# A change to a kernel

A Trainium2 kernel in raw Bass. Each change is traced through the code before it is run; then its result is given, and at the end why.

## The inputs

From the reference program:

~~~python
kernel_name = 'mk_adj_preln_d2_adj_r2_103d2d'
_drawn_inputs = setup_inputs
def setup_inputs(seed: int=0):
    np.random.seed(seed)
    _w = jnp.asarray
    def _rec_inputs():
        import jax
        import jax.numpy as jnp
        _gk = jax.random.key(seed)
        x = -0.000929 + 1 * jax.random.normal(jax.random.fold_in(_gk, 1), (4096, 128), jnp.float32)
        _w = (1.0 + jnp.arange(4096, dtype=jnp.float32)) ** (-0.5)
        _w = _w / _w.mean()
        _pij = jnp.clip(0.000976562 * _w[:, None] * _w[None, :], 0.0, 1.0)
        _a = jax.random.uniform(jax.random.fold_in(_gk, 2), (4096, 4096)) < _pij
        _a = jnp.logical_or(_a, jnp.eye(4096, dtype=bool))
        _af = _a.astype(jnp.float32)
        adj = _af
        return (x, adj)
    x, adj = _rec_inputs()
    def _L0_gnn_setup():
        import jax, jax.numpy as jnp
        import numpy as np
        N = 4096
        D = 128
        EDGE_P = 0.005
        key = jax.random.key(seed)
        kx, ka, kb = jax.random.split(key, 3)
        x = jax.random.normal(kx, (N, D), dtype=jnp.float32)
        adj = (jax.random.uniform(ka, (N, N)) < EDGE_P).astype(jnp.float32)
        adj = jnp.maximum(adj, jnp.eye(N, dtype=jnp.float32))
        beta = jax.random.uniform(kb, (1,), dtype=jnp.float32)
        return {'x': x, 'adj': adj, 'beta': beta}
    _L0_gnn_all = _L0_gnn_setup()
    _L0_gnn_in = {k: v for k, v in _L0_gnn_all.items() if k in ('beta',)}
    del _L0_gnn_all
    def _L1_gnn_setup():
        import jax, jax.numpy as jnp
        import numpy as np
        key = jax.random.key(seed)
        k1, k2, k3, k4 = jax.random.split(key, 4)
        n, in_dim, out_dim = (8192, 128, 128)
        h = jax.random.normal(k1, (n, in_dim), dtype=jnp.float32)
        adj = jax.random.uniform(k2, (n, n), dtype=jnp.float32)
        W_self = jax.random.normal(k3, (in_dim, out_dim), dtype=jnp.float32) * (1.0 / np.sqrt(in_dim))
        W_neigh = jax.random.normal(k4, (in_dim, out_dim), dtype=jnp.float32) * (1.0 / np.sqrt(in_dim))
        return {'h': h, 'adj': adj, 'W_self': W_self, 'W_neigh': W_neigh}
    _L1_gnn_all = _L1_gnn_setup()
    _L1_gnn_in = {k: v for k, v in _L1_gnn_all.items() if k in ('W_self', 'W_neigh')}
    del _L1_gnn_all
    return {'x': x, 'adj': adj, 'L0_gnn_beta': _L0_gnn_in['beta'], 'L1_gnn_W_self': _L1_gnn_in['W_self'], 'L1_gnn_W_neigh': _L1_gnn_in['W_neigh']}
def setup_inputs(seed=0):
    import zlib
    import numpy as np
    out = dict(_drawn_inputs(seed))
    spreads = {}
    factors = {}
    for name, (base, spread) in spreads.items():
        noise = np.random.default_rng([zlib.crc32(name.encode()), seed]).standard_normal(out[name].shape)
        drawn = base * np.exp(spread * noise) if base else spread * noise
        out[name] = jnp.asarray(drawn.astype(out[name].dtype))
    for name, factor in factors.items():
        out[name] = (out[name] * factor).astype(out[name].dtype)
    return out
~~~

## The kernel

This version passes the check below. Parts that the changes do not touch are left out, as marked.

~~~python
import concourse.bass as bass
from concourse import mybir
from contextlib import ExitStack
def gnn_program(nc, x_in, adj_in, beta_in, w_self_in, w_neigh_in, out):
    fp32, fp16, fp8 = mybir.dt.float32, mybir.dt.float16, mybir.dt.float8e4
    u8, i32 = mybir.dt.uint8, mybir.dt.int32
    ALU, ACT = mybir.AluOpType, mybir.ActivationFunctionType
    N, D = x_in.shape
    P = 128
    T = N // P
    ROWS = 512
    TPS = ROWS // P
    NS = N // ROWS
    PAIR, _, _ = pair_order(N)
    NP = len(PAIR)
    FAR = [k for k in range(NP) if PAIR[k][2]]
    NT = len(FAR)
    FAR_BEFORE = [sum(m < k for m in FAR) for k in range(NP + 1)]
    FIRST = [min(k for k in range(NP) if PAIR[k][0] == s) for s in range(NS)] + [NP]
    TILE = 2 * ROWS
    AW = 130
    WS = 32.0
    HS = 256.0
    E_BITS = 14
    LN2 = 0.6931471805599453
    EPS = 1e-5
    EPS_COS = 1e-7
    INV_PLAIN = 2.01 ** -0.5
    FACTOR_MAX = 2.0 ** 23
    FP8_ONE = 0x38
    TW = 2 * D + 1
    XP = 4
    TX = T // XP
    LEAD = 3
    x_v = x_in.rearrange("(t p) d -> p t d", p=P)
    out_v = out.rearrange("(t p) d -> p t d", p=P)
    inv_row = nc.dram_tensor("inverse_norms", [N], fp32, kind="Internal").ap()
    ctx = ExitStack()
    with ctx:
        def sb(name, shape, dt):
            return ctx.enter_context(nc.sbuf_tensor(name, shape, dt))
        def sem(name):
            return ctx.enter_context(nc.semaphore(name))
# ... lines 44 to 51 left out
        x_again = sb("x_again", [P, ROWS], fp32)
        ident = sb("ident", [P, P], fp32)[:, :]
        inv_eps = sb("inv_eps", [P, T], fp32)[:, :]
        small = sb("small", [P, 100], fp32)
        mean_h = sb("mean_h", [P, D], fp32)
        ps = ctx.enter_context(nc.psum_tensor("ps", [P, 8, 512], fp32))
        adj_t = adj_tb[:, :].bitcast(fp8)
        word16, near16, far16 = [b[:, :].bitcast(fp16) for b in (word, near, far)]
        room = [0] * NS
        def early(g, count):
            at = g * T * ROWS + 8 * ROWS + room[g]
            room[g] += 4 * count
            assert room[g] <= (T - 8) * ROWS
            return adj_t[:, at:at + 4 * count].bitcast(fp32)
# ... lines 66 to 68 left out
        mv = early(7, T * 2)
        var_e, rstd, scale_h, bias_h, norm2, norm2_g, rnorm, rnorm_s = [early(7, T) for _ in range(8)]
        ones_w = early(6, P)
        h_sum = early(6, TPS * D)
        def h_rows(a, b):
            half, lo = h_half[a * 2 // T], a * 2 // T * (T // 2)
            return half[:, (a - lo) * D:(b - lo) * D]
# ... lines 76 to 78 left out
        def by_tile(ap):
            return ap.rearrange("p (t d) -> p t d", d=D)
# ... lines 81 to 106 left out
        den_s = small[:, 16:20]
        rden = small[:, 20:24]
        stats2 = small[:, 48:48 + 6 * TPS]
        mv2 = small[:, 72:72 + 2 * TPS]
        ne_p = small[:, 80:84]
        def mean2(s):
            return small[:, 84 + s % 2 * TPS:84 + (s % 2 + 1) * TPS]
        def var2(s):
            return small[:, 92 + s % 2 * TPS:92 + (s % 2 + 1) * TPS]
        x_v3 = x_sb[:, :].rearrange("p (t a) -> p t a", a=AW)
        def x_row(t):
            return x_sb[:, t * AW:t * AW + D]
        def unit_hi(t, tiles):
# ... lines 120 to 124 left out
        def h2_rows(a, b):
            return unit_t[:, :].bitcast(fp32)[:, a * D:b * D]
        def near_adj(k):
            s, p, _ = PAIR[k]
            at = (s * T + 2 * p) * ROWS
            return slice(at, at + TILE)
# ... lines 131 to 136 left out
        def agg_bank(g):
            return 4 * ((g + 1) % 2)
        def post_bank(g):
            return agg_bank(g) if g < NS - 1 else agg_bank(g + 1)
        def out_bank(g, t):
            return post_bank(g) + (3 if g == NS - 1 and t == TPS - 1 else 2)
        def transpose_bank(g):
            return 4 + g if g < 4 else (2, 3, 0, 1)[g - 4]
        def tab(t, lo=0, hi=TW):
            return table[:, t * TW + lo:t * TW + hi]
        tab_v = table[:, :].rearrange("p (t w) -> p t w", w=TW)
        mv2_v = mv2.rearrange("p (t c) -> p t c", c=2)
        def acc_bank(s, b):
            return (2 if s == NS - 1 else 0) + b
        def acc(s, t, lo=0, hi=D + 1):
            return ps[:, acc_bank(s, t // 2), (t % 2) * AW + lo:(t % 2) * AW + hi]
        FAR_ACC, TURN = 2, 3
        def far_acc(c, lo=0, hi=D + 1):
            return ps[:, FAR_ACC, c * AW + lo:c * AW + hi]
        def two_rows(bank):
            return ps[:, bank, 0:2 * AW].rearrange("p (t a) -> p t a", a=AW)[:, :, 0:D + 1]
        def score(k, c):
            return ps[:, 5 + (2 * k + c) % 3, :]
        def turned(k, c):
            return ps[:, TURN + c, :]
        def ring(buffer, k, c=0, chunks=2):
            at = k % 2 * TILE + c * ROWS
            return buffer[:, at:at + chunks * ROWS]
        def half(buffer16, k, c, t, part, tiles=1):
            at = 2 * (k % 2 * TILE + c * ROWS + t * P) + part
            return buffer16[:, at:at + 2 * tiles * P].rearrange("p (n two) -> p n two", two=2)[:, :, 0] if part == 0 else \
                buffer16[:, at - 1:at - 1 + 2 * tiles * P].rearrange("p (n two) -> p n two", two=2)[:, :, 1]
        HIGH, LOW = 1, 0
# ... lines 170 to 175 left out
        s_out = sem("out_stored")
        s_ident = sem("ident_ready")
        s_first = sem("constants_ready")
        s_mean = sem("mean_copied")
        s_hsum = sem("h_partial_sum")
        s_step = sem("dve_step")
        s_var = sem("variance_ready")
        s_rstd = sem("rstd_ready")
        s_scales = sem("scales_ready")
        s_h = sem("h_ready")
# ... lines 186 to 193 left out
        s_ulo = sem("unit_lo_ready")
# ... lines 195 to 206 left out
        s_spill = sem("far_rows_added")
        s_evac = sem("acc_bank_evacuated")
        s_x2 = sem("attention_added")
        s_mixed = sem("rows_mixed")
        s_var2 = sem("variance2_ready")
        s_pool2 = sem("pool_step2")
        s_rs2 = sem("scales2_ready")
# ... lines 214 to 233 left out
        def _(sp):
# ... lines 235 to 261 left out
            for g in range(NS - 1):
                sp.wait_ge(s_res, g + 1)
                sp.dma_start(out_v[:, g * TPS:(g + 1) * TPS, :], x_v3[:, g * TPS:(g + 1) * TPS, 0:D]).then_inc(s_out, 16)
            for a, b in ((T - TPS, T - 1), (T - 1, T)):
                sp.wait_ge(s_res, NS + 1 + b - (T - 1))
                sp.dma_start(out_v[:, a:b, :], x_v3[:, a:b, 0:D]).then_inc(s_out, 16)
            sp.wait_ge(s_out, 16 * (NS + 1))
        @block.gpsimd
        def _(pool):
            pool.memset(c_scale, HS).then_inc(s_first, 1)
            pool.memset(c_minus, -1.0).then_inc(s_first, 1)
            pool.memset(neg_half, -0.5).then_inc(s_first, 1)
            pool.memset(ident, 0.0).then_inc(s_ident, 1)
            pool.memset(ones_w, 1.0).then_inc(s_first, 1)
            pool.memset(tab_v[:, :, 2 * D:TW], 1.0).then_inc(s_first, 1)
            pool.wait_ge(s_ident, 1)
            pool.affine_select(out=ident, in_=ident, compare_op=ALU.not_equal, fill=1.0, base=0,
                               pattern=[[-1, P]], channel_multiplier=1).then_inc(s_ident, 1)
            pool.wait_ge(s_first, 3)
            def low_parts(g):
                a, b = g * TPS, (g + 1) * TPS
                pool.wait_ge(s_hh, g + 1)
                pool.tensor_tensor(tab_v[:, a:b, 0:D], by_tile(h_rows(a, b)), tab_v[:, a:b, D:2 * D], ALU.subtract
                                   ).then_inc(s_tab, 1)
            def inverse_std(i):
                part = slice(i * TX, (i + 1) * TX)
                pool.wait_ge(s_var, i + 1)
                pool.tensor_tensor(rstd[:, part], var_e[:, part], neg_half, ALU.pow).then_inc(s_rstd, 1)
            def inverse_norm(i):
                part = slice(i * TX, (i + 1) * TX)
                pool.wait_ge(s_norm2, i + 1)
                pool.tensor_tensor(rnorm[:, part], norm2_g[:, part], neg_half, ALU.pow).then_inc(s_rnorm, 1)
            def scaled_inverse_norm(i):
                pool.wait_ge(s_rnorm, i + 1)
                pool.tensor_scalar(rnorm_s[:, i * TX:(i + 1) * TX], rnorm[:, i * TX:(i + 1) * TX], HS, None, ALU.mult
                                   ).then_inc(s_rnorm_s, 1)
            def convert(k):
                slot = k % 2
                pool.wait_ge(s_near_in[slot], (k // 2 + 1) * 16)
                pool.tensor_scalar(adj_tb[:, near_adj(k)], stage[:, slot * TILE:(slot + 1) * TILE], FP8_ONE, 0.0,
                                   ALU.mult, ALU.add).then_inc(s_adjd, 1)
            def mask_near(k):
                pool.wait_ge(s_elo, 2 * (k + 1))
                pool.wait_ge(s_adjd, k + 1)
                if k >= 2:
                    pool.wait_ge(s_pvd, k - 1)
                pool.tensor_tensor(ring(near, k), ring(word, k), adj_t[:, near_adj(k)], ALU.mult).then_inc(s_near, 1)
            inverse_std(0)
            convert(0)
            inverse_std(1)
            convert(1)
            inverse_std(2)
            inverse_norm(0)
            scaled_inverse_norm(0)
# ... lines 316 to 322 left out
                inverse_norm(i)
                if i == 2:
                    scaled_inverse_norm(2)
            convert(2)
            low_parts(0)
            pool.wait_ge(s_max, 1)
            pool.tensor_reduce(out=max_inv_all[0:1, :], in_=max_inv, axis=mybir.AxisListType.C, op=ALU.max
                               ).then_inc(s_max, 1)
            pool.wait_ge(s_max, 2)
            pool.tensor_scalar(small_norm[0:1, :], max_inv_all[0:1, :], INV_PLAIN / HS, None, ALU.is_gt
                               ).then_inc(s_flag, 1)
            def second_low(g):
                a, b = g * TPS, (g + 1) * TPS
                pool.wait_ge(s_hh2, g + 1)
                pool.tensor_tensor(tab_v[:, a:b, 0:D], by_tile(h2_rows(a, b)), tab_v[:, a:b, D:2 * D], ALU.subtract
                                   ).then_inc(s_tab2, 1)
            def scales_of_x2(s):
                var, mean = var2(s), mean2(s)
                at = s * 3
                pool.wait_ge(s_var2, s + 1)
                pool.tensor_tensor(var, var, neg_half[:, 0:TPS], ALU.pow).then_inc(s_pool2, 1)
                pool.wait_ge(s_pool2, at + 1)
                pool.tensor_tensor(var, var, c_scale, ALU.mult).then_inc(s_pool2, 1)
                pool.wait_ge(s_pool2, at + 2)
                pool.tensor_tensor(mean, mean, var, ALU.mult).then_inc(s_pool2, 1)
                pool.wait_ge(s_pool2, at + 3)
                pool.tensor_tensor(mean, mean, c_minus, ALU.mult).then_inc(s_rs2, 1)
            for k in range(NP):
                s, at = PAIR[k][0], k - FIRST[PAIR[k][0]]
                mask_near(k)
                if k + LEAD < NP:
                    convert(k + LEAD)
                if s == 0 and k % 2 == 0 and k // 2 + 1 < NS:
                    low_parts(k // 2 + 1)
                if 1 <= s <= 6 and at == 4 - s // 6:
                    scales_of_x2(s - 1)
                if 1 <= s <= 5 and at == 7 - s // 5 * 2:
                    second_low(s - 1)
            second_low(5)
            scales_of_x2(6)
            scales_of_x2(7)
# ... lines 364 to 371 left out
        def _(act):
            act.preload_act_table(ACT.Exp)
            def unit_high(g):
                act.wait_ge(s_tp, g + 1)
                act.activation(unit_hi(g * TPS, TPS), ps[:, transpose_bank(g), :], ACT.Copy).then_inc(s_uhi, 1)
            for i in range(XP):
                act.wait_ge(s_scales, i + 1)
                for t in range(i * TX, (i + 1) * TX):
                    act.activation(h_rows(t, t + 1), x_row(t), ACT.Relu, bias=bias_h[:, t:t + 1], scale=scale_h[:, t:t + 1]
                                   ).then_inc(s_h, 1)
            act.wait_ge(s_h, T)
            for i, g in enumerate((1, 5)):
                act.wait_ge(s_rnorm_s, i + 1)
                for t in range(g * TPS, (g + 1) * TPS):
                    act.activation(u_rows(t, t + 1), h_rows(t, t + 1), ACT.Copy, scale=rnorm_s[:, t:t + 1]
                                   ).then_inc(s_unit_a, 1)
            def table_high(g):
                a, b = g * TPS, (g + 1) * TPS
                act.activation(tab_v[:, a:b, D:2 * D], by_tile(h_rows(a, b)), ACT.Copy).then_inc(s_hh, 1)
            for g in range(0, NS, 2):
                if g == 6:
                    act.wait_ge(s_flag, 1)
                    any_small = act.value_load(small_norm[0:1, :], min_val=0, max_val=1)
                unit_high(g)
                unit_high(g + 1)
                if g == 0:
                    for tg in range(4):
                        table_high(tg)
            def convert(k):
                m = FAR_BEFORE[k]
                slot = 2 + m % 2
                act.wait_ge(s_far_in[m % 2], (m // 2 + 1) * 16)
                if k == FIRST[2]:
                    act.wait_ge(s_tab, NS)
                    act.wait_ge(s_mean, 1)
                act.activation(far_adj(k, adj_tb), stage[:, slot * TILE:(slot + 1) * TILE].rearrange("p (t c) -> p t c", t=TPS),
                               ACT.Copy, scale=float(FP8_ONE)).then_inc(s_adjt, 1)
            def load_inverse_norms(k):
                s = PAIR[k][0]
                for c in range(2):
                    act.dma_start(ring(word, k, c, 1), inv_row[s * ROWS:(s + 1) * ROWS].partition_broadcast(P)
                                  ).then_inc(s_inv, 16)
            def exps(k, general):
                if k >= 2:
                    act.wait_ge(s_near, k - 1)
# ... lines 417 to 423 left out
                    act.wait_ge(s_scores, 2 * k + c + 1)
                    act.activation(half(word16, k, c, 0, HIGH, TPS), score(k, c), ACT.Exp, bias=exp_bias, scale=exp_scale)
                    act.activation(score(k, c), score(k, c), ACT.Exp, bias=exp_bias, scale=exp_scale).then_inc(s_exp, 1)
            def second_h(s):
                act.wait_ge(s_rs2, s + 1)
                for i in range(TPS):
                    t = s * TPS + i
                    act.activation(h2_rows(t, t + 1), x_row(t), ACT.Relu, bias=mean2(s)[:, i:i + 1], scale=var2(s)[:, i:i + 1]
                                   ).then_inc(s_h2, 1)
            def second_high(s):
                a, b = s * TPS, (s + 1) * TPS
                act.wait_ge(s_h2, b)
                act.activation(tab_v[:, a:b, D:2 * D], by_tile(h2_rows(a, b)), ACT.Copy).then_inc(s_hh2, 1)
            def all_exps(general):
                for k in range(NP):
                    s, at = PAIR[k][0], k - FIRST[PAIR[k][0]]
                    exps(k, general)
                    if k + 2 < NP and PAIR[k + 2][2]:
                        convert(k + 2)
                    if s == 0 and k < 4:
                        table_high(4 + k)
                    if 1 <= s <= 5 and at == 6 - s // 5:
                        second_h(s - 1)
                        second_high(s - 1)
            with act.If(any_small < 1):
                all_exps(False)
            with act.If(any_small > 0):
# ... lines 451 to 472 left out
        def _(dve):
            steps = [0]
            def then(ins):
                steps[0] += 1
                ins.then_inc(s_step, 1)
                dve.wait_ge(s_step, steps[0])
            mv_v = mv.rearrange("p (t c) -> p t c", c=2)
            def variances(i):
                dve.wait_ge(s_x[i], 16)
                for t in range(i * TX, (i + 1) * TX):
                    last = dve.bn_stats(stats[:, t * 6:(t + 1) * 6], x_row(t))
                then(last)
                for t in range(i * TX, (i + 1) * TX):
                    last = dve.bn_aggr(mv[:, t * 2:(t + 1) * 2], stats[:, t * 6:(t + 1) * 6])
                then(last)
                dve.tensor_scalar(var_e[:, i * TX:(i + 1) * TX], mv_v[:, i * TX:(i + 1) * TX, 1], EPS, None,
                                  ALU.add).then_inc(s_var, 1)
            def scales(i):
                part = slice(i * TX, (i + 1) * TX)
# ... lines 492 to 504 left out
            def units(i, tiles=TX):
                dve.wait_ge(s_rnorm, i + 1)
                for t in range(i * TX, i * TX + tiles):
                    dve.tensor_scalar(u_rows(t, t + 1), h_rows(t, t + 1), rnorm[:, t:t + 1], HS,
                                      ALU.mult, ALU.mult).then_inc(s_unit, 1)
            def unit_low(g):
                dve.wait_ge(s_uhi, g + 1)
                dve.tensor_tensor(unit_lo(g * TPS, TPS), ps[:, transpose_bank(g), :], unit_hi(g * TPS, TPS), ALU.subtract
                                  ).then_inc(s_ulo, 1)
# ... lines 514 to 534 left out
            units(2, TPS)
            unit_low(0)
            units(3)
            dve.tensor_reduce(out=max_inv, in_=rnorm, axis=mybir.AxisListType.X, op=ALU.max).then_inc(s_max, 1)
            unit_low(1)
            unit_low(2)
            unit_low(3)
# ... lines 542 to 545 left out
            def step_of(ins):
                steps[0] += 1
                ins.then_inc(s_step, 1)
                return steps[0]
            def evacuate(s):
                dve.wait_ge(s_pvd, FIRST[s + 1])
                if s == 0:
                    dve.tensor_scalar(mean_h[:, :], ps[:, 0, 3 * D:4 * D], 1.0 / (HS * N), None, ALU.mult
                                      ).then_inc(s_mean, 1)
                for b in range(2):
                    rows = x_v3[:, s * TPS + 2 * b:s * TPS + 2 * b + 2, 0:D + 1]
                    if s == 0:
                        dve.tensor_copy(rows, two_rows(acc_bank(s, b))).then_inc(s_evac, 1)
                    else:
                        dve.wait_ge(s_spill, FAR_BEFORE[FIRST[s]])
                        dve.tensor_tensor(rows, two_rows(acc_bank(s, b)), rows, ALU.add).then_inc(s_evac, 1)
            def new_rows(s):
                dve.wait_ge(s_evac, 2 * (s + 1))
                then(dve.tensor_scalar(den_s, x_v3[:, s * TPS:(s + 1) * TPS, D], HS, 1e-30, ALU.mult, ALU.max))
                then(dve.reciprocal(rden, den_s))
                dve.tensor_scalar(ne_p, den_s, 1e-30, 1.0, ALU.is_le, ALU.mult)
                dve.wait_ge(s_xr, 16 * (s + 1))
                for t in range(TPS):
                    row = x_row(s * TPS + t)
                    last = dve.scalar_tensor_tensor(row, row, rden[:, t:t + 1], x_again[:, t * D:(t + 1) * D], ALU.mult, ALU.add)
                last.then_inc(s_x2, 1)
                dve.wait_ge(s_x2, s + 1)
                dve.wait_ge(s_mean, 1)
                for t in range(TPS):
                    row = x_row(s * TPS + t)
                    last = dve.scalar_tensor_tensor(row, mean_h[:, :], ne_p[:, t:t + 1], row, ALU.mult, ALU.add)
                last.then_inc(s_mixed, 1)
            def row_stats(s):
                dve.wait_ge(s_mixed, s + 1)
                for t in range(TPS):
                    done = step_of(dve.bn_stats(stats2[:, 6 * t:6 * (t + 1)], x_row(s * TPS + t)))
                return done
            def row_scales(s, done):
                dve.wait_ge(s_step, done)
                for t in range(TPS):
                    done = step_of(dve.bn_aggr(mv2[:, 2 * t:2 * (t + 1)], stats2[:, 6 * t:6 * (t + 1)]))
                if s >= 2:
                    dve.wait_ge(s_h2, (s - 1) * TPS)
                dve.wait_ge(s_step, done)
                then(dve.tensor_copy(mean2(s), mv2_v[:, :, 0]))
                dve.tensor_scalar(var2(s), mv2_v[:, :, 1], EPS, None, ALU.add).then_inc(s_var2, 1)
            def scale_scores(k, c):
                p, f = PAIR[k][1], ring(word, k, c, 1)
                at = 3 * (2 * k + c)
                dve.wait_ge(s_inv, 32 * (k + 1))
                dve.wait_ge(s_scores, 2 * k + c + 1)
                dve.tensor_scalar(f, f, inv_eps[:, 2 * p + c:2 * p + c + 1], 1.0, ALU.mult, ALU.add).then_inc(s_factor, 1)
                dve.wait_ge(s_factor, at + 1)
                dve.tensor_scalar(f, f, FACTOR_MAX, None, ALU.min).then_inc(s_factor, 1)
                dve.wait_ge(s_factor, at + 2)
                dve.reciprocal(f, f).then_inc(s_factor, 1)
                dve.wait_ge(s_factor, at + 3)
                dve.tensor_tensor(score(k, c), score(k, c), f, ALU.mult).then_inc(s_scaled, 1)
            def low_part(k, c):
                dve.wait_ge(s_exp, 2 * k + c + 1)
                dve.tensor_tensor(half(word16, k, c, 0, LOW, TPS), score(k, c), half(word16, k, c, 0, HIGH, TPS), ALU.subtract
                                  ).then_inc(s_elo, 1)
            def words(k, general):
                if general:
                    scale_scores(k, 0)
                    scale_scores(k, 1)
                low_part(k, 0)
                low_part(k, 1)
            def mask_far(k):
                m = FAR_BEFORE[k]
                dve.wait_ge(s_turn, m + 1)
                dve.wait_ge(s_adjt, m + 1)
                if m >= 2:
                    dve.wait_ge(s_pvt, m - 1)
                dve.tensor_tensor(
                    ring(far, m).rearrange("p (c t n) -> p c t n", c=2, t=TPS),
                    ps[:, TURN:TURN + 2, :].rearrange("p c (t n) -> p c t n", t=TPS),
                    far_adj(k, adj_t).rearrange("p t (c n) -> p c t n", c=2), ALU.mult).then_inc(s_far, 1)
            def spill(k):
                s, p, _ = PAIR[k]
                rows = x_v3[:, 2 * p:2 * p + 2, 0:D + 1]
                dve.wait_ge(s_pvt, FAR_BEFORE[k] + 1)
                if s == 0:
                    dve.tensor_copy(rows, two_rows(FAR_ACC)).then_inc(s_spill, 1)
                else:
                    if k == FIRST[s]:
                        dve.wait_ge(s_spill, FAR_BEFORE[k])
                    dve.tensor_tensor(rows, two_rows(FAR_ACC), rows, ALU.add).then_inc(s_spill, 1)
            def partial_sum(i):
                a, b = i * T // TPS, (i + 1) * T // TPS
                dve.tensor_reduce(out=h_sum[:, i * D:(i + 1) * D], in_=h_rows(a, b).rearrange("p (t d) -> p d t", d=D),
                                  axis=mybir.AxisListType.X, op=ALU.add).then_inc(s_hsum, 1)
            def attention(general):
                words(0, general)
                words(1, general)
                for k in range(NP):
                    s, at = PAIR[k][0], k - FIRST[PAIR[k][0]]
                    if s >= 1 and at == 0:
                        evacuate(s - 1)
                    if k + 1 < NP and PAIR[k + 1][2]:
                        mask_far(k + 1)
                    if k + 2 < NP:
                        words(k + 2, general)
                    if PAIR[k][2]:
                        spill(k)
                    if s == 0 and 3 <= k < 3 + TPS:
                        partial_sum(k - 3)
                    if s >= 1 and at == 0:
                        new_rows(s - 1)
                    if s >= 1 and at == 1:
                        done = row_stats(s - 1)
                    if s >= 1 and at == 2:
                        row_scales(s - 1, done)
                row_scales(NS - 2, done)
                evacuate(NS - 1)
                new_rows(NS - 1)
                done = row_stats(NS - 1)
                row_scales(NS - 1, done)
# ... lines 664 to 667 left out
            with dve.If(any_small > 0):
                dve.wait_ge(s_rnorm, XP)
                dve.tensor_scalar(inv_eps[:, 0:T], rnorm, EPS_COS * HS * HS, None, ALU.mult).then_inc(s_inv_eps, 1)
                dve.wait_ge(s_inv_eps, 1)
                attention(True)
# ... lines 673 to 675 left out
            def result(g, cols, products):
                dve.wait_ge(s_post_m, products)
                bank = out_bank(g, cols.start // D)
                rows = x_v3[:, g * TPS + cols.start // D:g * TPS + cols.stop // D, 0:D]
                dve.scalar_tensor_tensor(rows, ps[:, bank, cols].rearrange("p (t d) -> p t d", d=D), 1.0 / (HS * WS), rows,
                                         ALU.mult, ALU.add).then_inc(s_res, 1)
# ... lines 682 to 700 left out
            for t in range(TPS):
# ... lines 702 to 711 left out
                then(dve.tensor_copy(neigh_p[:, own], neigh[:, own]))
                dve.tensor_tensor(neigh_p[:, low], neigh[:, own], neigh_p[:, own], ALU.subtract).then_inc(s_neigh, 1)
                if t == 1:
                    result(g - 1, slice(0, ROWS), g)
# ... lines 716 to 718 left out
            result(g, slice(3 * D, 4 * D), g + 3)
        @block.tensor
        def _(pe):
            pe.wait_ge(s_ident, 2)
            def unit_transpose(g):
                if g == 0:
                    pe.wait_ge(s_unit_p, TPS)
                elif g in (1, 5):
                    pe.wait_ge(s_unit_a, TPS if g == 1 else 2 * TPS)
                else:
                    pe.wait_ge(s_unit, (g - 1 if g < 5 else g - 2) * TPS)
                for t in range(TPS):
                    last = pe.transpose(ps[:, transpose_bank(g), t * P:(t + 1) * P], u_rows(g * TPS + t, g * TPS + t + 1), ident)
                last.then_inc(s_tp, 1)
            def score_product(k, c, i):
                s, p, _ = PAIR[k]
                q = 2 * k + c
                if i == 0 and q >= 3:
                    pe.wait_ge(s_elo, q - 2)
                j = unit_lo(2 * p + c, 1) if i == 0 else unit_hi(2 * p + c, 1)
                rows = unit_lo(s * TPS, TPS) if i == 1 else unit_hi(s * TPS, TPS)
                ins = pe.matmul(score(k, c), j, rows, start=i == 0, stop=i == 2)
                if i == 2:
                    ins.then_inc(s_scores, 1)
            def turn(k, c, t):
                m = FAR_BEFORE[k]
                if c == 0 and t == 0 and m >= 1:
                    pe.wait_ge(s_far, m)
                if t == 0:
                    pe.wait_ge(s_elo, 2 * k + c + 1)
                ins = pe.transpose(turned(k, c)[:, t * P:(t + 1) * P], ring(word, k, c, 1)[:, t * P:(t + 1) * P], ident)
                if c == 1 and t == TPS - 1:
                    ins.then_inc(s_turn, 1)
            def scores_and_turns(k, n):
                new, flip = k < NP, n < NP and PAIR[n][2]
                for i in range(8):
                    if new and i < 6:
                        score_product(k, i // 3, i % 3)
                    if flip:
                        turn(n, i // TPS, i % TPS)
            def attend_far(k):
                s, p, _ = PAIR[k]
                m = FAR_BEFORE[k]
                pe.wait_ge(s_far, m + 1)
                if m >= 1:
                    pe.wait_ge(s_spill, m)
                for c in range(2):
                    for t in range(TPS):
                        rows = s * TPS + t
                        high, low = half(far16, m, c, t, HIGH), half(far16, m, c, t, LOW)
                        pe.matmul(far_acc(c), high, tab(rows, D, TW), start=c == 0 and t == 0, stop=False,
                                  skip_group_check=True)
                        pe.matmul(far_acc(c, 0, D), high, tab(rows, 0, D), start=False, stop=False, skip_group_check=True)
                        last = pe.matmul(far_acc(c), low, tab(rows, D, TW), start=False, stop=t == TPS - 1,
                                         skip_group_check=True)
                last.then_inc(s_pvt, 1)
            def attend_near(k):
                s, p, _ = PAIR[k]
                first, end = k == FIRST[s], k == FIRST[s + 1] - 1
                if s == 0 and k % 2 == 0:
                    pe.wait_ge(s_tab, k // 2 + 1)
                if first and s == NS - 1:
                    pe.wait_ge(s_spill, NT)
                    pe.wait_ge(s_far, NT)
                elif first and s >= 1:
                    pe.wait_ge(s_evac, 2 * s)
                pe.wait_ge(s_near, k + 1)
                for c in range(2):
                    for t in range(TPS):
                        rows = 2 * p + c
                        high, low = half(near16, k, c, t, HIGH), half(near16, k, c, t, LOW)
                        pe.matmul(acc(s, t), high, tab(rows, D, TW), start=first and c == 0 and t % 2 == 0, stop=False,
                                  skip_group_check=True)
                        pe.matmul(acc(s, t, 0, D), high, tab(rows, 0, D), start=False, stop=False, skip_group_check=True)
                        last = pe.matmul(acc(s, t), low, tab(rows, D, TW), start=False, stop=end and c == 1,
                                         skip_group_check=True)
                last.then_inc(s_pvd, 1)
            def mean_products():
                pe.wait_ge(s_hsum, TPS)
                for i in range(TPS):
                    pe.matmul(ps[:, 0, 3 * D:4 * D], ones_w, h_sum[:, i * D:(i + 1) * D], start=False, stop=False,
                              skip_group_check=True)
            for g in range(NS):
                unit_transpose(g)
            pe.wait_ge(s_ulo, NS)
            pe.wait_ge(s_first, 5)
            scores_and_turns(0, NP)
            scores_and_turns(1, NP)
            for k in range(NP):
                scores_and_turns(k + 2, k + 1)
                if PAIR[k][2]:
                    attend_far(k)
                attend_near(k)
                if k == 10:
                    mean_products()
            def transpose_parts(g, which, tiles):
                dst = ps[:, post_bank(g) + which, :].bitcast(fp16)
                for part in range(2):
# ... lines 817 to 836 left out
            ALL = range(TPS)
# ... lines 838 to 922 left out
            multiply_parts(g, 1, [3])
def pair_order(n):
    steps, pairs = n // 512, n // 256
    order = [(s, p, p // 2 > s) for s in range(steps)
             for p in ([*range(pairs)] if s == 0 else [*range(2 * s + 2, pairs), 2 * s, 2 * s + 1])]
    return order, steps, pairs
def packed(adj):
    import numpy as _np
    n = adj.shape[0]
    order, steps, pairs = pair_order(n)
# ... lines 933 to 941 left out
_INS = ["x", "adj", "L0_gnn_beta", "L1_gnn_W_self", "L1_gnn_W_neigh"]
def kernel(**inputs):
# ... lines 944 to 949 left out
    for name in _INS:
        a = _np.ascontiguousarray(packed(inputs[name]) if name == "adj" else inputs[name])
        arrays[f"in_{name}_dram"] = a
        args.append(nc.dram_tensor(f"in_{name}_dram", a.shape, _mybir.dt.from_np(a.dtype), kind="ExternalInput").ap())
    shape = inputs["x"].shape
    args.append(nc.dram_tensor("out_0_dram", shape, _mybir.dt.float32, kind="ExternalOutput").ap())
# ... lines 956 to 959 left out
~~~

## The check

Each version is built for the chip and then run in the instruction-level simulator with its race detector on. The run must end, and the outputs must be finite and agree with the reference within bounds. A version can fail by a data race, a semaphore race, a deadlock, NaN or inf, wrong values, a read of memory that it has not written, or a refusal by the build. The simulator fills memory that was never written with NaN and refuses most reads of bytes that still belong to an earlier tile. The race detector takes semaphore waits and drains, with what follows from them, as order. Queue order serves between TensorE's matmuls and transposes, except in the row-tile case below; on another engine it does not order a compute instruction's write after an earlier compute instruction's read, whatever the distance. It also counts as data races, when nothing orders them, two engines on one PSUM bank and 32-partition quadrant, reads included; two matmuls from different row tiles of one tiling mode into one bank and quadrant; and two Pool instructions in which different Q7 cores both read or both write the same 16 partitions, the cores being counted from each operand's start partition. A wait on an engine's compute instruction covers its earlier compute instructions. Most reads of SBUF or PSUM bytes last written under another tensor's name are refused, padding included.

## Change 1, to the kernel above

~~~diff
--- before.py
+++ after.py
@@ -28,6 +28,7 @@
     INV_PLAIN = 2.01 ** -0.5
     FACTOR_MAX = 2.0 ** 23
     FP8_ONE = 0x38
+    TINY = 2.0 ** -100
     TW = 2 * D + 1
     XP = 4
     TX = T // XP
@@ -52,8 +53,8 @@
         x_again = sb("x_again", [P, ROWS], fp32)
         ident = sb("ident", [P, P], fp32)[:, :]
         inv_eps = sb("inv_eps", [P, T], fp32)[:, :]
-        small = sb("small", [P, 100], fp32)
-        mean_h = sb("mean_h", [P, D], fp32)
+        small = sb("small", [P, 92], fp32)
+        no_edge = sb("no_edge", [P, AW], fp32)
         ps = ctx.enter_context(nc.psum_tensor("ps", [P, 8, 512], fp32))
         adj_t = adj_tb[:, :].bitcast(fp8)
         word16, near16, far16 = [b[:, :].bitcast(fp16) for b in (word, near, far)]
@@ -69,7 +70,6 @@
         mv = early(7, T * 2)
         var_e, rstd, scale_h, bias_h, norm2, norm2_g, rnorm, rnorm_s = [early(7, T) for _ in range(8)]
         ones_w = early(6, P)
-        h_sum = early(6, TPS * D)
         def h_rows(a, b):
             half, lo = h_half[a * 2 // T], a * 2 // T * (T // 2)
             return half[:, (a - lo) * D:(b - lo) * D]
@@ -108,11 +108,10 @@
         rden = small[:, 20:24]
         stats2 = small[:, 48:48 + 6 * TPS]
         mv2 = small[:, 72:72 + 2 * TPS]
-        ne_p = small[:, 80:84]
         def mean2(s):
             return small[:, 84 + s % 2 * TPS:84 + (s % 2 + 1) * TPS]
         def var2(s):
-            return small[:, 92 + s % 2 * TPS:92 + (s % 2 + 1) * TPS]
+            return small[:, 24 + s % 2 * TPS:24 + (s % 2 + 1) * TPS]
         x_v3 = x_sb[:, :].rearrange("p (t a) -> p t a", a=AW)
         def x_row(t):
             return x_sb[:, t * AW:t * AW + D]
@@ -141,7 +140,7 @@
         def out_bank(g, t):
             return post_bank(g) + (3 if g == NS - 1 and t == TPS - 1 else 2)
         def transpose_bank(g):
-            return 4 + g if g < 4 else (2, 3, 0, 1)[g - 4]
+            return (5, 6, 7, 4, 3, 2, 0, 1)[g]
         def tab(t, lo=0, hi=TW):
             return table[:, t * TW + lo:t * TW + hi]
         tab_v = table[:, :].rearrange("p (t w) -> p t w", w=TW)
@@ -176,8 +175,8 @@
         s_out = sem("out_stored")
         s_ident = sem("ident_ready")
         s_first = sem("constants_ready")
-        s_mean = sem("mean_copied")
-        s_hsum = sem("h_partial_sum")
+        s_hsum = sem("h_summed")
+        s_mean = sem("no_edge_row_ready")
         s_step = sem("dve_step")
         s_var = sem("variance_ready")
         s_rstd = sem("rstd_ready")
@@ -207,7 +206,6 @@
         s_spill = sem("far_rows_added")
         s_evac = sem("acc_bank_evacuated")
         s_x2 = sem("attention_added")
-        s_mixed = sem("rows_mixed")
         s_var2 = sem("variance2_ready")
         s_pool2 = sem("pool_step2")
         s_rs2 = sem("scales2_ready")
@@ -272,9 +270,10 @@
             pool.memset(c_minus, -1.0).then_inc(s_first, 1)
             pool.memset(neg_half, -0.5).then_inc(s_first, 1)
             pool.memset(ident, 0.0).then_inc(s_ident, 1)
-            pool.memset(ones_w, 1.0).then_inc(s_first, 1)
+            pool.memset(ones_w, 1.0).then_inc(s_ident, 1)
+            pool.memset(no_edge[:, D:D + 1], N * TINY).then_inc(s_first, 1)
             pool.memset(tab_v[:, :, 2 * D:TW], 1.0).then_inc(s_first, 1)
-            pool.wait_ge(s_ident, 1)
+            pool.wait_ge(s_ident, 2)
             pool.affine_select(out=ident, in_=ident, compare_op=ALU.not_equal, fill=1.0, base=0,
                                pattern=[[-1, P]], channel_multiplier=1).then_inc(s_ident, 1)
             pool.wait_ge(s_first, 3)
@@ -307,9 +306,7 @@
                     pool.wait_ge(s_pvd, k - 1)
                 pool.tensor_tensor(ring(near, k), ring(word, k), adj_t[:, near_adj(k)], ALU.mult).then_inc(s_near, 1)
             inverse_std(0)
-            convert(0)
             inverse_std(1)
-            convert(1)
             inverse_std(2)
             inverse_norm(0)
             scaled_inverse_norm(0)
@@ -323,14 +320,15 @@
                 inverse_norm(i)
                 if i == 2:
                     scaled_inverse_norm(2)
-            convert(2)
-            low_parts(0)
+            convert(0)
             pool.wait_ge(s_max, 1)
             pool.tensor_reduce(out=max_inv_all[0:1, :], in_=max_inv, axis=mybir.AxisListType.C, op=ALU.max
                                ).then_inc(s_max, 1)
             pool.wait_ge(s_max, 2)
             pool.tensor_scalar(small_norm[0:1, :], max_inv_all[0:1, :], INV_PLAIN / HS, None, ALU.is_gt
                                ).then_inc(s_flag, 1)
+            convert(1)
+            convert(2)
             def second_low(g):
                 a, b = g * TPS, (g + 1) * TPS
                 pool.wait_ge(s_hh2, g + 1)
@@ -348,16 +346,17 @@
                 pool.wait_ge(s_pool2, at + 3)
                 pool.tensor_tensor(mean, mean, c_minus, ALU.mult).then_inc(s_rs2, 1)
             for k in range(NP):
-                s, at = PAIR[k][0], k - FIRST[PAIR[k][0]]
+                s = PAIR[k][0]
                 mask_near(k)
+                if s == 0 and k % 2 == 0:
+                    low_parts(k // 2)
                 if k + LEAD < NP:
                     convert(k + LEAD)
-                if s == 0 and k % 2 == 0 and k // 2 + 1 < NS:
-                    low_parts(k // 2 + 1)
-                if 1 <= s <= 6 and at == 4 - s // 6:
-                    scales_of_x2(s - 1)
-                if 1 <= s <= 5 and at == 7 - s // 5 * 2:
-                    second_low(s - 1)
+                for done in range(NS - 2):
+                    if k == FIRST[done + 1] + 4:
+                        scales_of_x2(done)
+                    if k == FIRST[done + 1] + 8:
+                        second_low(done)
             second_low(5)
             scales_of_x2(6)
             scales_of_x2(7)
@@ -394,9 +393,6 @@
                     any_small = act.value_load(small_norm[0:1, :], min_val=0, max_val=1)
                 unit_high(g)
                 unit_high(g + 1)
-                if g == 0:
-                    for tg in range(4):
-                        table_high(tg)
             def convert(k):
                 m = FAR_BEFORE[k]
                 slot = 2 + m % 2
@@ -424,9 +420,9 @@
                     act.wait_ge(s_scores, 2 * k + c + 1)
                     act.activation(half(word16, k, c, 0, HIGH, TPS), score(k, c), ACT.Exp, bias=exp_bias, scale=exp_scale)
                     act.activation(score(k, c), score(k, c), ACT.Exp, bias=exp_bias, scale=exp_scale).then_inc(s_exp, 1)
-            def second_h(s):
+            def second_h(s, a=0, b=TPS):
                 act.wait_ge(s_rs2, s + 1)
-                for i in range(TPS):
+                for i in range(a, b):
                     t = s * TPS + i
                     act.activation(h2_rows(t, t + 1), x_row(t), ACT.Relu, bias=mean2(s)[:, i:i + 1], scale=var2(s)[:, i:i + 1]
                                    ).then_inc(s_h2, 1)
@@ -436,15 +432,17 @@
                 act.activation(tab_v[:, a:b, D:2 * D], by_tile(h2_rows(a, b)), ACT.Copy).then_inc(s_hh2, 1)
             def all_exps(general):
                 for k in range(NP):
-                    s, at = PAIR[k][0], k - FIRST[PAIR[k][0]]
                     exps(k, general)
                     if k + 2 < NP and PAIR[k + 2][2]:
                         convert(k + 2)
-                    if s == 0 and k < 4:
-                        table_high(4 + k)
-                    if 1 <= s <= 5 and at == 6 - s // 5:
-                        second_h(s - 1)
-                        second_high(s - 1)
+                    if k < NS:
+                        table_high(k)
+                    for s in range(NS - 3):
+                        if k == FIRST[s + 1] + 6:
+                            second_h(s, 0, 2)
+                        if k == FIRST[s + 1] + 7:
+                            second_h(s, 2, TPS)
+                            second_high(s)
             with act.If(any_small < 1):
                 all_exps(False)
             with act.If(any_small > 0):
@@ -477,6 +475,7 @@
                 ins.then_inc(s_step, 1)
                 dve.wait_ge(s_step, steps[0])
             mv_v = mv.rearrange("p (t c) -> p t c", c=2)
+            no_edge_two = no_edge[:, 0:D + 1].unsqueeze(1).broadcast_to([P, 2, D + 1])
             def variances(i):
                 dve.wait_ge(s_x[i], 16)
                 for t in range(i * TX, (i + 1) * TX):
@@ -535,6 +534,8 @@
             units(2, TPS)
             unit_low(0)
             units(3)
+            dve.wait_ge(s_hsum, 1)
+            dve.tensor_scalar(no_edge[:, 0:D], ps[:, transpose_bank(NS - 1), 0:D], TINY, None, ALU.mult).then_inc(s_mean, 1)
             dve.tensor_reduce(out=max_inv, in_=rnorm, axis=mybir.AxisListType.X, op=ALU.max).then_inc(s_max, 1)
             unit_low(1)
             unit_low(2)
@@ -549,34 +550,24 @@
                 return steps[0]
             def evacuate(s):
                 dve.wait_ge(s_pvd, FIRST[s + 1])
-                if s == 0:
-                    dve.tensor_scalar(mean_h[:, :], ps[:, 0, 3 * D:4 * D], 1.0 / (HS * N), None, ALU.mult
-                                      ).then_inc(s_mean, 1)
                 for b in range(2):
                     rows = x_v3[:, s * TPS + 2 * b:s * TPS + 2 * b + 2, 0:D + 1]
                     if s == 0:
-                        dve.tensor_copy(rows, two_rows(acc_bank(s, b))).then_inc(s_evac, 1)
+                        dve.tensor_tensor(rows, two_rows(acc_bank(s, b)), no_edge_two, ALU.add).then_inc(s_evac, 1)
                     else:
                         dve.wait_ge(s_spill, FAR_BEFORE[FIRST[s]])
                         dve.tensor_tensor(rows, two_rows(acc_bank(s, b)), rows, ALU.add).then_inc(s_evac, 1)
             def new_rows(s):
                 dve.wait_ge(s_evac, 2 * (s + 1))
-                then(dve.tensor_scalar(den_s, x_v3[:, s * TPS:(s + 1) * TPS, D], HS, 1e-30, ALU.mult, ALU.max))
+                then(dve.tensor_scalar(den_s, x_v3[:, s * TPS:(s + 1) * TPS, D], HS, None, ALU.mult))
                 then(dve.reciprocal(rden, den_s))
-                dve.tensor_scalar(ne_p, den_s, 1e-30, 1.0, ALU.is_le, ALU.mult)
                 dve.wait_ge(s_xr, 16 * (s + 1))
                 for t in range(TPS):
                     row = x_row(s * TPS + t)
                     last = dve.scalar_tensor_tensor(row, row, rden[:, t:t + 1], x_again[:, t * D:(t + 1) * D], ALU.mult, ALU.add)
                 last.then_inc(s_x2, 1)
+            def row_stats(s):
                 dve.wait_ge(s_x2, s + 1)
-                dve.wait_ge(s_mean, 1)
-                for t in range(TPS):
-                    row = x_row(s * TPS + t)
-                    last = dve.scalar_tensor_tensor(row, mean_h[:, :], ne_p[:, t:t + 1], row, ALU.mult, ALU.add)
-                last.then_inc(s_mixed, 1)
-            def row_stats(s):
-                dve.wait_ge(s_mixed, s + 1)
                 for t in range(TPS):
                     done = step_of(dve.bn_stats(stats2[:, 6 * t:6 * (t + 1)], x_row(s * TPS + t)))
                 return done
@@ -605,12 +596,6 @@
                 dve.wait_ge(s_exp, 2 * k + c + 1)
                 dve.tensor_tensor(half(word16, k, c, 0, LOW, TPS), score(k, c), half(word16, k, c, 0, HIGH, TPS), ALU.subtract
                                   ).then_inc(s_elo, 1)
-            def words(k, general):
-                if general:
-                    scale_scores(k, 0)
-                    scale_scores(k, 1)
-                low_part(k, 0)
-                low_part(k, 1)
             def mask_far(k):
                 m = FAR_BEFORE[k]
                 dve.wait_ge(s_turn, m + 1)
@@ -626,36 +611,40 @@
                 rows = x_v3[:, 2 * p:2 * p + 2, 0:D + 1]
                 dve.wait_ge(s_pvt, FAR_BEFORE[k] + 1)
                 if s == 0:
-                    dve.tensor_copy(rows, two_rows(FAR_ACC)).then_inc(s_spill, 1)
+                    dve.tensor_tensor(rows, two_rows(FAR_ACC), no_edge_two, ALU.add).then_inc(s_spill, 1)
                 else:
                     if k == FIRST[s]:
                         dve.wait_ge(s_spill, FAR_BEFORE[k])
                     dve.tensor_tensor(rows, two_rows(FAR_ACC), rows, ALU.add).then_inc(s_spill, 1)
-            def partial_sum(i):
-                a, b = i * T // TPS, (i + 1) * T // TPS
-                dve.tensor_reduce(out=h_sum[:, i * D:(i + 1) * D], in_=h_rows(a, b).rearrange("p (t d) -> p d t", d=D),
-                                  axis=mybir.AxisListType.X, op=ALU.add).then_inc(s_hsum, 1)
             def attention(general):
-                words(0, general)
-                words(1, general)
+                for k in range(2):
+                    for c in range(2):
+                        if general:
+                            scale_scores(k, c)
+                    for c in range(2):
+                        low_part(k, c)
                 for k in range(NP):
                     s, at = PAIR[k][0], k - FIRST[PAIR[k][0]]
                     if s >= 1 and at == 0:
                         evacuate(s - 1)
+                    if s >= 1 and at == 1:
+                        new_rows(s - 1)
+                    if s >= 1 and at == 2:
+                        done = row_stats(s - 1)
+                    if s >= 1 and at == 3:
+                        row_scales(s - 1, done)
+                    if k + 2 < NP:
+                        if general:
+                            scale_scores(k + 2, 0)
+                            scale_scores(k + 2, 1)
+                        low_part(k + 2, 0)
+                    if PAIR[k][2]:
+                        spill(k)
+                    if k + 2 < NP:
+                        low_part(k + 2, 1)
                     if k + 1 < NP and PAIR[k + 1][2]:
                         mask_far(k + 1)
-                    if k + 2 < NP:
-                        words(k + 2, general)
-                    if PAIR[k][2]:
-                        spill(k)
-                    if s == 0 and 3 <= k < 3 + TPS:
-                        partial_sum(k - 3)
-                    if s >= 1 and at == 0:
-                        new_rows(s - 1)
-                    if s >= 1 and at == 1:
-                        done = row_stats(s - 1)
-                    if s >= 1 and at == 2:
-                        row_scales(s - 1, done)
+                done = row_stats(NS - 2)
                 row_scales(NS - 2, done)
                 evacuate(NS - 1)
                 new_rows(NS - 1)
@@ -719,7 +708,7 @@
             result(g, slice(3 * D, 4 * D), g + 3)
         @block.tensor
         def _(pe):
-            pe.wait_ge(s_ident, 2)
+            pe.wait_ge(s_ident, 3)
             def unit_transpose(g):
                 if g == 0:
                     pe.wait_ge(s_unit_p, TPS)
@@ -749,13 +738,14 @@
                 ins = pe.transpose(turned(k, c)[:, t * P:(t + 1) * P], ring(word, k, c, 1)[:, t * P:(t + 1) * P], ident)
                 if c == 1 and t == TPS - 1:
                     ins.then_inc(s_turn, 1)
-            def scores_and_turns(k, n):
-                new, flip = k < NP, n < NP and PAIR[n][2]
-                for i in range(8):
-                    if new and i < 6:
-                        score_product(k, i // 3, i % 3)
-                    if flip:
-                        turn(n, i // TPS, i % TPS)
+            def scores(k):
+                for c in range(2):
+                    for i in range(3):
+                        score_product(k, c, i)
+            def turns(k):
+                for c in range(2):
+                    for t in range(TPS):
+                        turn(k, c, t)
             def attend_far(k):
                 s, p, _ = PAIR[k]
                 m = FAR_BEFORE[k]
@@ -793,24 +783,40 @@
                         last = pe.matmul(acc(s, t), low, tab(rows, D, TW), start=False, stop=end and c == 1,
                                          skip_group_check=True)
                 last.then_inc(s_pvd, 1)
-            def mean_products():
-                pe.wait_ge(s_hsum, TPS)
-                for i in range(TPS):
-                    pe.matmul(ps[:, 0, 3 * D:4 * D], ones_w, h_sum[:, i * D:(i + 1) * D], start=False, stop=False,
-                              skip_group_check=True)
-            for g in range(NS):
-                unit_transpose(g)
+            def sum_of_h(a, b):
+                for t in range(a, b):
+                    pe.wait_ge(s_h, t + 1)
+                    last = pe.matmul(ps[:, transpose_bank(NS - 1), 0:D], ones_w, h_rows(t, t + 1), start=t == 0, stop=t == T - 1)
+                if b == T:
+                    last.then_inc(s_hsum, 1)
+            sum_of_h(0, T - TX)
+            unit_transpose(0)
+            unit_transpose(1)
+            sum_of_h(T - TX, T)
+            unit_transpose(2)
+            pe.wait_ge(s_ulo, 2)
+            scores(0)
+            unit_transpose(3)
+            unit_transpose(4)
+            unit_transpose(5)
+            unit_transpose(6)
+            pe.wait_ge(s_mean, 1)
+            unit_transpose(7)
+            pe.wait_ge(s_ulo, 3)
+            scores(1)
             pe.wait_ge(s_ulo, NS)
             pe.wait_ge(s_first, 5)
-            scores_and_turns(0, NP)
-            scores_and_turns(1, NP)
             for k in range(NP):
-                scores_and_turns(k + 2, k + 1)
+                if k + 2 < NP:
+                    scores(k + 2)
                 if PAIR[k][2]:
                     attend_far(k)
-                attend_near(k)
-                if k == 10:
-                    mean_products()
+                else:
+                    attend_near(k)
+                if k + 1 < NP and PAIR[k + 1][2]:
+                    turns(k + 1)
+                if PAIR[k][2]:
+                    attend_near(k)
             def transpose_parts(g, which, tiles):
                 dst = ps[:, post_bank(g) + which, :].bitcast(fp16)
                 for part in range(2):
@@ -923,8 +929,12 @@
             multiply_parts(g, 1, [3])
 def pair_order(n):
     steps, pairs = n // 512, n // 256
-    order = [(s, p, p // 2 > s) for s in range(steps)
-             for p in ([*range(pairs)] if s == 0 else [*range(2 * s + 2, pairs), 2 * s, 2 * s + 1])]
+    order = []
+    for s in range(steps):
+        own, later = [2 * s, 2 * s + 1], [*range(2 * s + 2, pairs)]
+        at = 0 if s == 0 else min(2, len(later) - 1) if later else 0
+        mine = own + later if s == 0 or not later else later[:at] + own[:1] + later[at:at + 1] + own[1:] + later[at + 1:]
+        order += [(s, p, p // 2 > s) for p in mine]
     return order, steps, pairs
 def packed(adj):
     import numpy as _np
~~~

### Trace

1. The diff, hunk by hunk.
- Adds `TINY`; `small` 100 to 92 columns; `mean_h` becomes `no_edge` [P,130].
- Drops `h_sum` and `ne_p`; `var2` moves to `small[24:32]`.
- `transpose_bank` becomes (5,6,7,4,3,2,0,1).
- Renames `s_hsum`/`s_mean`, drops `s_mixed`.
- Pool: `ones_w` counts on `s_ident`, `no_edge` column on `s_first`; converts, `low_parts`, `scales_of_x2`, `second_low` move.
- ACT: `table_high` and `second_h` move.
- DVE: the no-edge row is computed early; rows are seeded in `evacuate`/`spill`; the loop is reordered.
- PE: `sum_of_h`, earlier `scores`, unmixed `turns`.
- `pair_order` puts own pairs near the start of each step.

2. Order table. Step sizes are 16,14,12,10,8,6,4,2, so FIRST = 0,16,30,42,52,60,66,70,72. s=1 runs 4,5,2,6,3,7...; s=6 runs 14,12,15,13; s=7 runs 14,15. Steps 1 to 6 start with a far pair, so the waits tied to `k == FIRST[s]` in `spill` and to `k == FIRST[2]` in ACT `convert` still execute.

3. Constants. `s_first` gets c_scale, c_minus, neg_half, no_edge column, tab column = 5, matching `pe.wait_ge(s_first, 5)`. `s_ident` gets ident, ones_w, affine = 3; Pool waits 2, PE waits 3. All increments come from Pool, so no other increment can satisfy them.

4. Space. `small` loses 8 columns and `no_edge` gains 2, so the total shrinks. New `small` views end at mean2, 84+8 = 92. `var2` at 24:32 misses rden (20:24) and stats2 (48:72). Who else uses 24:48 is in lines left out, so nothing is concluded from it.

5. `sum_of_h` writes bank 1, columns 0:128, with start at t=0 and stop at 31. The transposes in between go to banks 5 and 6. Does anything touch bank 1 before DVE reads it? DVE waits `s_hsum` 1, and PE waits `s_mean` 1 before `unit_transpose(7)` in bank 1. The fp32 operands `ones_w` and `h_rows` are covered by `s_ident` 3 and `s_h` t+1. Both ends are guarded.

6. Startup cycle? PE needs `s_unit_p`, then `s_unit_a` 4, then `s_h` 32; none of them needs `s_hsum`. DVE `unit_low(0)` needs `s_uhi` 1, which needs `unit_transpose(0)`, issued after `s_h` 24. DVE then waits `s_hsum`, computes the row and the max, and `unit_low(1)` releases PE's `s_ulo` 2. Pool reaches `s_max` after only `convert(0)`; the flag then releases ACT at g=6. PE transposes 3 to 7 need unit counts 8, 12, 8 (ACT), 16, 20, from DVE units 1, 2 and 3 and ACT. No cycle in the printed lines.

7. Early scores. score(0,0), score(0,1) are banks 5 and 6, freed by `s_ulo` 2 (g=0 and g=1). score(1,0) is bank 7, freed by `s_ulo` 3. score(1,1) is bank 5 again: q=3 waits `s_elo` 1, from `low_part(0,0)`, which needs only scores(0) and exps(0). ACT gets there because transpose 7 was issued before scores(1). The operands are tiles 0 to 3, group 0, ready at `s_ulo` 1. Banks 2, 3, 4, 0, 1 are next used after `s_ulo` NS.

8. Is `no_edge` read on DVE before its same-engine write is complete? The Trainium skill's Vector page says queue order alone does not make such a read safe. The first read is `spill(2)`, after `s_pvt` 1; PE issued that product after `wait_ge(s_mean, 1)`. The wait carries the order. Column D, by Pool memset, precedes the Pool results that DVE awaited (`s_rnorm`). Column 129 is not read.

9. Seed values. Tiles 4 to 31 are seeded once in s=0 spills, tiles 0 to 3 once in `evacuate(0)`. Row gets TINY·sum(h·256), denominator N·TINY = 2^-88. With no edges the quotient after HS is the mean of h; otherwise the addition vanishes against sums of exponentials. Denominator times 256 is 2^-80 and its reciprocal 2^80 is finite. The operand pair is one PSUM, one SBUF with a zero step: legal on DVE.

10. Steady loop, k=20 to 21. DVE iteration k: low_part(k+2,0), spill(k), low_part(k+2,1), mask_far(k+1). PE iteration k: scores(k+2) needs `s_elo` up to 2k+3, from DVE iteration k-1; attend_far(k) needs mask_far(k), iteration k-1; turns(k+1) needs low_part(k+1,1), iteration k-1. Spill then has its product and mask_far its turn. At k=16 `evacuate(0)` waits `s_pvd` 16; attend_near(15) is in PE iteration 15, before scores(18). PE's attend_near(16) waits `s_evac` 2, from that evacuate. At k=70 PE waits `s_spill` and `s_far` NT, last produced in iterations 68 and 67. No cycle.

11. Word ring: exps(j) overwrites what turns(j-2) reads. turns(j-2) is in PE iteration j-3, before scores(j) in j-2, and exps waits `s_scores`. Ordered. Banks 3 and 4 are held by `s_far` m, bank 2 by `s_spill` m.

12. Later `low_parts(7)`, Pool k=14 instead of 12. Does `convert(16)` at k=13 destroy h if h sits in group 1's early space? It writes adjacency tiles 8 and 9, the first 1024 bytes there. Group 7's rows sit at least 12 tiles, 6144 bytes, into a half. At most tiles 16, 17 would be hit, consumed by low_parts(4) at k=8, and `s_pvd` 12 covers `s_tab` 6. convert(17) follows low_parts(7) and reaches only bytes 1024 to 2048. By Pool k=21 `s_pvd` 20 covers `s_tab` 8. ACT waits `s_tab` NS for tiles 8 and up elsewhere.

13. Table readiness: attend_near(k) waits `s_tab` k//2+1; Pool gives it after mask_near(k), needing table_high(k//2) at ACT k//2. For k=0, 8, 14 the producer is never behind its consumer. attend_far(2) uses group 0, ready since k=0.

14. Second phase. Pool scales at 20, 34, 46, 56, 64, 70; DVE row_scales at 19, 33, 45, 55, 63, 69; ACT second_h at 22/23, 36/37, 48/49, 58/59, 66/67; second_low at 24, 38, 50, 60, 68, with 5 after the loop. `s_pool2` counts stay in order 0 to 7. row_scales(5) waits `s_h2` 16, reached at ACT 59; row_scales(6) waits 20, reached at 67. For s=7 only at=0 and 1 exist, and `done = row_stats(NS - 2)` after the loop supplies the stats.

15. Removed mixing and `s_mixed`: `row_stats` now waits `s_x2` s+1, incremented by the last row write; that also protects rden before the next reciprocal. mv2's last read precedes later `then` waits.

16. Left out: u_rows, unit_lo, far_adj, exps, norms, load_x_again, packed and the post phase. They are not judged. `new_rows` is one pair later, and no printed line depends on the old place.

17. Weighing: no fault follows from printed lines. The riskiest new access is the DVE read of PSUM bank 1 into `no_edge`, closed by `pe.wait_ge(s_mean, 1)`, which also orders the later reads. The remaining doubt is columns 24:32 of `small` and the unseen loads. The forecast is a pass.

Verdict before the run: it passes the check (chance of passing: 80 in 100).

### Result

The version passed the check. It also gave the right result on a Trainium2 chip.

## Why change 1 passed

A near version deadlocked:

~~~text
DeadlockException: Deadlock detected!
simulate(): machine quiescent with 31 timeline(s) still parked — deadlock:
  core 0 I-3033: parked on SemWait { wait: SyncWait { sync_type: semaphore, id: 128, ant_name: Some("unit_hi_ready"), wait_mode: sem_ge_imm, wait_value: Some(6), wait_reg: None }, receive_overhead_ns: 7 }
  core 0 I-397: parked on SemWait { wait: SyncWait { sync_type: semaphore, id: 136, ant_name: Some("word_chunk_ready"), wait_mode: sem_ge_imm, wait_value: Some(2), wait_reg: None }, receive_overhead_ns: 8 }
[cut]
~~~

From that version to this one:

~~~diff
--- before.py
+++ after.py
@@ -799,10 +799,10 @@
             unit_transpose(3)
             unit_transpose(4)
-            pe.wait_ge(s_ulo, 3)
-            scores(1)
             unit_transpose(5)
             unit_transpose(6)
             pe.wait_ge(s_mean, 1)
             unit_transpose(7)
+            pe.wait_ge(s_ulo, 3)
+            scores(1)
             pe.wait_ge(s_ulo, NS)
             pe.wait_ge(s_first, 5)
~~~

PE issues its queue in order, so a wait in front of a transpose also holds back that transpose.

The tightest place is `scores(1)`. Its second chunk has q = 3, and `if i == 0 and q >= 3: pe.wait_ge(s_elo, q - 2)` waits for `s_elo` 1. That comes from DVE `low_part(0, 0)`, which needs `s_exp` 1 from ACT. ACT starts `exps` only after its loop of `unit_high(g)` and `unit_high(g + 1)`, whose last member waits for `s_tp` 8, signalled by `unit_transpose(7)`. In this version `unit_transpose(7)` stands in front of `scores(1)`, so the chain ends in work already issued.

In the near version `scores(1)` stood before `unit_transpose(5)`. PE then waits for a word chunk that depends on three transposes behind it in its own queue. The message fits: `unit_hi_ready` at 6 is likely DVE's `unit_low(5)`, which needs the sixth transpose group. `word_chunk_ready` at 2 is likely Pool's `mask_near(0)`, a victim. PE's own park is in the cut part.

The rule, that a wait must not depend on work queued behind it, comes from the code's order and the message.

The bank-1 sum is also guarded: `pe.wait_ge(s_mean, 1)` holds `unit_transpose(7)` until DVE has read it.

The trace in hindsight. The forecast was right. Step 7 decided it: "transpose 7 was issued before scores(1)" is exactly the order the near version broke.

One step is partly false. Step 10 takes "k=20 to 21" and gives iteration k a `spill(k)` and an `attend_far(k)`. By the trace's own step 2, the pairs of s = 1 run 4, 5, 2, 6, 3, 7 from k = 16, so k = 20 is pair 3, an own pair with neither. The description holds for k = 21, and the waits still close.

Step 12 rested on left-out lines for where `h_half` lies. Step 4 left columns 24 to 32 of `small` open, and step 16 the unseen loads. The pass settles these for the checker and the chip run for its result.

To carry over. When products are moved earlier among setup work on an in-order engine, follow each wait inside them, including one on a reused PSUM bank, through the other engines, and check that it needs nothing queued behind it.
